# A change to a kernel

A Trainium2 kernel in raw Bass. Each change is traced through the code before it is run; then its result is given, and at the end why.

## The inputs

From the reference program:

~~~python
kernel_name = 'mk_flamingo_gated_d2_seqx_r4_e16a57'
~~~

The reference program's inputs, by name, type and shape:

~~~text
x: float32 [4, 1024, 256]
ctx_1024: float32 [4, 64, 256]
mask_Bx1x1xS2_bf1: bool [4, 1, 1, 64]
g_xattn: float32 [2]
g_ffn: float32 [2]
L0_xattn_Wq: float32 [256, 256]
L0_xattn_Wk: float32 [256, 256]
L0_xattn_Wv: float32 [256, 256]
L0_xattn_Wo: float32 [256, 256]
L0_ffn_input_ids: int32 [2, 128]
L0_ffn_gate_w: float32 [16, 256]
L0_ffn_gate_b: float32 [16]
L0_ffn_w13: float32 [16, 256, 256]
L0_ffn_w2: float32 [16, 256, 128]
L0_ffn_w13_s: float32 [256, 256]
L0_ffn_w2_s: float32 [256, 128]
L1_xattn_Wq: float32 [256, 256]
L1_xattn_Wkv: float32 [256, 512]
L1_xattn_Wout: float32 [256, 256]
L1_xattn_bout: float32 [256]
L1_ffn_weight: float32 [256, 256]
L1_ffn_ln_gamma: float32 [256]
L1_ffn_ln_beta: float32 [256]
~~~

## The kernel

This version passes the check below. Parts that the changes do not touch are left out, as marked.

~~~python
from contextlib import ExitStack
import concourse.bass as bass
from concourse import mybir
import numpy as np
ACT = mybir.ActivationFunctionType
ALU = mybir.AluOpType
AX = mybir.AxisListType
F32, F16, BF16 = mybir.dt.float32, mybir.dt.float16, mybir.dt.bfloat16
U8, U32 = mybir.dt.uint8, mybir.dt.uint32
RADD = bass.bass_isa.ReduceOp.add
RMAX = bass.bass_isa.ReduceOp.max
P = 128
B, L, D = 4, 1024, 256
CTX = 64
H, DH = 16, 16
KH = D // P
NT = B * L // P
CH = 512
TC = CH // P
# ... lines 20 to 24 left out
WS = 64.0
G = 4
NG = H // G
UNITS = B * NG
KEYS = CTX + L
KT = (KEYS + P - 1) // P
PARTS = 3
# ... lines 32 to 41 left out
class Ring:
# ... lines 43 to 46 left out
        self.by = [e for _, e in products]
# ... lines 48 to 51 left out
    def full(self, c, name):
        return c * len(self.names) + self.full_before + self.names.index(name) + 1
    def moved(self, c, name):
        at = self.names.index(name)
        e = self.by[at]
        return e, c * self.by.count(e) + self.moved_before[e] + self.by[:at + 1].count(e)
    def free(self, c, name):
        at = self.names.index(name)
# ... lines 60 to 64 left out
def hold(eng, sem, n, tick):
    eng.wait_ge(sem, n)
    eng.sem_inc(tick, 1)
class Order:
    def __init__(self, eng, sem, base):
        self.eng, self.sem, self.base, self.n = eng, sem, base, 0
    def mark(self, ins):
        self.n += 1
        ins.then_inc(self.sem, 1)
    def wait(self):
        self.eng.wait_ge(self.sem, self.base + self.n)
    def hold(self, tick):
        hold(self.eng, self.sem, self.base + self.n, tick)
def flamingo(nc, x, ctxT, mask, g_xattn, g_ffn, wqT0, wkT0, wvT0, woT0, gwT, gb, w13T, w2T, w13sT, w2sT,
             wq1, wkv1, wout1, bout1, wf, gamma1, beta1, out):
    q_parts = nc.dram_tensor("q_parts", [B, KH, 2, PARTS, G * DH, L], BF16, kind="Internal").ap()
    k_parts = nc.dram_tensor("k_parts", [B, KH, 2, PARTS, G * DH, KEYS], BF16, kind="Internal").ap()
    v_parts = nc.dram_tensor("v_parts", [UNITS, P, KT * G * 32], F32, kind="Internal").ap()
    with ExitStack() as ctx:
        def sb(name, shape, dt):
            return ctx.enter_context(nc.sbuf_tensor(name, shape, dt))
        ps = ctx.enter_context(nc.psum_tensor("ps", [P, 8, 512], F32))
        x_sb = sb("x_sb", [P, NT, D], F32)
        region0 = sb("region0", [P, NT * D], F32)
        region1 = sb("region1", [P, 13568], F32)
        region2 = sb("region2", [P, 13312], F32)
        small = sb("small", [P, 6656], F32)
        at = {}
        def view(region, name, shape, dt):
            size = 1
            for s in shape[1:]:
                size *= s
            words = size * mybir.dt.size(dt) // 4
            off = at.get(region.name, 0)
            at[region.name] = off + words
            assert off + words <= region.shape[1], (name, off + words)
            v = region[0:shape[0], off:off + words]
            if dt != F32:
                v = v.bitcast(dt)
            if len(shape) > 2:
                names = "abcd"[:len(shape) - 1]
                v = v.rearrange(f"p ({' '.join(names)}) -> p {' '.join(names)}",
                                **dict(zip(names[1:], shape[2:])))
            return v
        def reset(*regions):
            for r in regions:
                at[r.name] = 0
        s_tick = ctx.enter_context(nc.semaphore("tick"))
# ... lines 113 to 125 left out
        def tile_of(t):
            return x_sb[:, bass.ds(t, 1), :].rearrange("p a d -> p (a d)")
        LN_MARKS = 2
        def ln_vector(eng, order, c, eps, s_var, s_rstd, s_xn, free=None, dst=xn):
            for j in range(TC):
                ins = eng.bn_stats(stats[:, j, :], tile_of(c * TC + j))
            order.mark(ins)
            order.hold(s_tick)
            for j in range(TC):
                ins = eng.bn_aggr(mv[:, j, :], stats[:, j, :])
            order.mark(ins)
# ... lines 137 to 141 left out
            for j in range(TC):
                eng.tensor_scalar(dst[:, j, :], tile_of(c * TC + j), mv[:, j, 0:1], rstd[:, j:j + 1],
                                  ALU.subtract, ALU.mult).then_inc(s_xn, 1)
# ... lines 145 to 147 left out
        class Pe:
# ... lines 149 to 153 left out
            def wait_free(self, c, name):
                e, n = self.ring.free(c, name)
                self.eng.wait_ge(self.moved_sems[e], n)
# ... lines 157 to 159 left out
            def full(self, ins):
                ins.then_inc(self.full_sem, 1)
            def transpose_chunk(self, c, names, s_xn):
                for kh, name in enumerate(names):
# ... lines 164 to 169 left out
                    self.full(ins)
        def credit(ins, sem, n=1):
            ins.then_inc(sem, n)
        reset(region1, region2, small)
        kbd = view(region1, "kbd", [P, KH, B, 512], F32)
        prob = view(region1, "prob", [P, TC, H * CTX], F32)
        probT = view(region1, "probT", [P, H // 2, CH], F32)
        vbd = view(region1, "vbd", [P, B, H // 2 * 32], F32)
# ... lines 178 to 183 left out
        small_base = at["small"]
# ... lines 185 to 193 left out
        STAGES = 4
        stage = view(region0, "stage", [P, STAGES + 1, 3 * D], F32)
        with ExitStack() as sc:
            def sem(name):
                return sc.enter_context(nc.semaphore("p_" + name))
# ... lines 199 to 203 left out
            def _(sp):
                for dst, src in ((ctxT_sb, ctxT), (wkT_sb, wkT0), (wvT_sb, wvT0), (wqT_sb, wqT0), (woT_sb, woT0),
                                 (wf_sb[:], wf)):
                    sp.dma_start(dst, src.rearrange("(k p) n -> p k n", p=P)).then_inc(s_in, 16)
                sp.dma_start(mrow[0:1, :], mask.rearrange("b s -> (b s)").unsqueeze(0)).then_inc(s_in, 16)
                sp.wait_ge(s_in, 7 * 16)
# ... lines 210 to 257 left out
            def _(dve):
                order = Order(dve, s_self, 0)
                order.mark(nc.vector.memset(maskb[:], 0.0))
                dve.wait_ge(s_gate, 5 * 16 + 1)
                order.mark(nc.vector.tensor_scalar(boutb[:], boutb[:], tg[:, 1:2], None, ALU.mult))
                nc.vector.tensor_scalar(tgw[:], tg[:, 2:3], 1.0 / WS, None, ALU.mult)
                dve.wait_ge(s_in, 7 * 16)
                order.mark(nc.vector.tensor_scalar(mneg[0:1, :], mrow[0:1, :], -1.0, 3.0e38, ALU.add, ALU.mult))
                order.wait()
                order.mark(nc.vector.tensor_scalar(mneg[0:1, :], mneg[0:1, :], 10.0, None, ALU.mult))
# ... lines 268 to 272 left out
                order.mark(nc.vector.tensor_copy(kT_sb[:], ps[:, 0:KH, 0:B * CTX]))
                order.wait()
                dve.wait_ge(s_const, 1)
                for m in range(KH):
                    for j in range(8):
                        nc.vector.tensor_scalar(kbd[:, m, :, j * CTX:(j + 1) * CTX],
                                                kT_sb[:, m, :].rearrange("p (b k) -> p b k", b=B),
                                                bd[:, j:j + 1], None, ALU.mult)
                dve.wait_ge(s_v, B)
                for b in range(B):
                    for dup in range(2):
                        r = slice(64 * dup, 64 * dup + CTX)
# ... lines 285 to 287 left out
        at["small"] = small_base
# ... lines 289 to 295 left out
        junk = view(small, "junk", [P, 4], F32)
        with ExitStack() as sc:
            def sem(name):
                return sc.enter_context(nc.semaphore("a_" + name))
            queries = [("x0", "act"), ("x1", "act"), ("q0", "act"), ("q1", "act")]
            rest = [(f"pt{a}", "act") for a in range(8)] + [("oT0", "act"), ("oT1", "act"), ("o0", "dve"), ("o1", "dve")]
            CHUNKS, OF_ACT, OF_DVE = 2 * B, 14, 2
            ring_first = Ring(queries)
            ring = Ring(queries + rest, before=(4, 4, 0))
            ring_last = Ring(rest, before=(4 + (CHUNKS - 1) * 16, 4 + (CHUNKS - 1) * OF_ACT, (CHUNKS - 1) * OF_DVE))
            s_full, s_act, s_dve = sem("bank_full"), sem("act_moved"), sem("dve_moved")
            s_var, s_rstd, s_xn = sem("var"), sem("rstd"), sem("xn")
            s_scores, s_shift, s_exp, s_rsum, s_prob = (sem("scores"), sem("shifted"), sem("exp"), sem("rsum"), sem("prob"))
            s_self, s_vcur = sem("self"), sem("vcur")
            s_stage, s_high, s_staged = [sem(f"stage{i}") for i in range(STAGES + 1)], sem("high"), sem("staged")
# ... lines 311 to 314 left out
            def packed(t, k):
                return t[:, bass.ds(k, 1), :].rearrange("p a n -> p (a n)")
            @block.sync
            def _(sp):
                def load(at_, w13, w2):
                    sp.dma_start(stage[:, at_, 0:2 * D].rearrange("p (k n) -> p k n", k=KH),
                                 w13.rearrange("(k p) n -> p k n", p=P)).then_inc(s_stage[at_], 16)
                    sp.dma_start(stage[:, at_, 2 * D:3 * D], w2).then_inc(s_stage[at_], 16)
                load(STAGES, w13sT, w2sT)
                with sp.Fori(0, E // STAGES) as b:
                    for at_ in range(STAGES):
                        e = b * STAGES + at_
                        sp.wait_ge(s_staged, e + 1)
                        load(at_, w13T[:, bass.ds(e, 1), :].rearrange("p a n -> p (a n)"),
                             w2T[:, bass.ds(e, 1), :].rearrange("p a n -> p (a n)"))
# ... lines 330 to 335 left out
            def _(pool):
                def normalise(c):
                    for j in range(TC):
                        pool.wait_ge(s_rsum, c * TC + j + 1)
                        pr = prob[:, j, :].rearrange("p (h k) -> p h k", k=CTX)
                        nc.gpsimd.tensor_tensor(pr, pr, rsum[:, j, :].unsqueeze(2).to_broadcast([P, H, CTX]),
                                                ALU.mult).then_inc(s_prob, 1)
                def body(c, h, b, b_next, more):
                    if h == 0:
                        pool.wait_ge(s_act, c * OF_ACT + 4 + CREDIT)
                        nc.gpsimd.tensor_copy(vcur[:], vbd[:, bass.ds(b, 1), :].rearrange("p a n -> p (a n)")).then_inc(s_vcur, 1)
# ... lines 347 to 354 left out
            def _(act):
                credit(nc.scalar.activation(junk[:, 1:2], half[:, 0:1], ACT.Copy), s_act, CREDIT)
                def high(k, at_, n):
                    act.wait_ge(s_stage[at_], n * 32)
                    nc.scalar.activation(packed(w13h, k), stage[:, at_, 0:2 * D], ACT.Copy, scale=WS)
                    nc.scalar.activation(packed(w2h, k), stage[:, at_, 2 * D:3 * D], ACT.Copy, scale=WS).then_inc(s_high, 1)
                def move(rg, c, name, dst):
                    act.wait_ge(s_full, rg.full(c, name))
# ... lines 363 to 371 left out
                def move_probs(rg, c):
                    for a in range(8):
                        move(rg, c, f"pt{a}", probT[:, a, :])
# ... lines 375 to 377 left out
                def body(c, h, b, b_next, more):
                    move_queries(ring, c)
                    for expert in experts_beside(h, b):
                        high(*expert)
# ... lines 382 to 389 left out
                high(*SHARED)
                chunks(act, body)
                for expert in experts_beside(1, B - 1):
                    high(*expert)
# ... lines 394 to 396 left out
            def _(dve):
                credit(nc.vector.memset(junk[:, 2:3], 0.0), s_dve, CREDIT)
                credit(nc.vector.memset(junk[:, 3:4], 0.0), s_shift, 2)
                credit(nc.vector.memset(junk[:, 0:1], 0.0), s_staged, STAGES)
                def low(k, signal=True):
                    at_ = k[1]
                    dve.wait_ge(s_high, k[0] + 1)
                    nc.vector.scalar_tensor_tensor(out=packed(w13l, k[0]), in0=stage[:, at_, 0:2 * D], scalar=WS,
                                                   in1=packed(w13h, k[0]), op0=ALU.mult, op1=ALU.subtract)
                    ins = nc.vector.scalar_tensor_tensor(out=packed(w2l, k[0]), in0=stage[:, at_, 2 * D:3 * D], scalar=WS,
                                                         in1=packed(w2h, k[0]), op0=ALU.mult, op1=ALU.subtract)
                    if signal:
                        ins.then_inc(s_staged, 1)
                def shift(c, j, order):
# ... lines 411 to 413 left out
                    order.mark(nc.vector.tensor_reduce(nmx[:, j, :], s3, AX.X, ALU.max, negate=True))
# ... lines 415 to 418 left out
                def row_sum(c, j, order):
                    dve.wait_ge(s_exp, c * TC + j + 1)
                    order.mark(nc.vector.tensor_reduce(sums[:, j, :], prob[:, j, :].rearrange("p (h k) -> p h k", k=CTX),
# ... lines 422 to 424 left out
                def add(rg, period, c):
                    for k in range(2):
                        dve.wait_ge(s_full, rg.full(period, f"o{k}"))
                        xt = x_sb[:, bass.ds(c * TC + 2 * k, 2), :].rearrange("p t d -> p (t d)")
                        nc.vector.scalar_tensor_tensor(out=xt, in0=ps[:, rg.bank(f"o{k}"), :], scalar=tg[:, 0:1],
                                                       in1=xt, op0=ALU.mult, op1=ALU.add).then_inc(s_dve, 1)
# ... lines 431 to 439 left out
                def body(c, h, b, b_next, more):
                    order = Order(dve, s_self, c * EACH + FIRST)
                    if more:
                        ln_vector(nc.vector, order, c + 2, 1e-5, s_var, s_rstd, s_xn, free=(s_full, ring.full(c, "x1")))
# ... lines 444 to 448 left out
                ln_vector(nc.vector, order, 1, 1e-5, s_var, s_rstd, s_xn, free=(s_full, ring_first.full(0, "x1")))
# ... lines 450 to 457 left out
            def _(eng):
                sems = (s_full, s_act, s_dve)
                pe_first, pe, pe_last = (Pe(nc.tensor, rg, sems) for rg in (ring_first, ring, ring_last))
                def queries_of(pe, period, c):
                    for kh in range(KH):
# ... lines 463 to 468 left out
                        pe.full(ins)
                    for m in range(KH):
# ... lines 471 to 476 left out
                        pe.full(ins)
                def scores(c, b, j):
                    eng.wait_ge(s_shift, c * TC + j + 1)
                    for m in range(KH):
                        o = ps[:, 2 * (j % 2) + m, :]
                        nc.tensor.matmul(o, onesb[:], maskb[:, bass.ds(b, 1), :].rearrange("p a n -> p (a n)"),
                                         start=True, stop=False)
                        ins = nc.tensor.matmul(o, qT[:, m, j * P:(j + 1) * P],
                                               kbd[:, m, bass.ds(b, 1), :].rearrange("p a n -> p (a n)"),
                                               start=False, stop=True)
                    ins.then_inc(s_scores, 1)
                def transposed_probs(pe, period, c):
# ... lines 489 to 505 stand in the diff
                    for m in range(KH):
                        pe.wait_free(period, f"oT{m}")
                        pe.wait_moved(period, f"pt{4 * m + 3}")
                        for j in range(4):
                            a = 4 * m + j
                            ins = nc.tensor.matmul(pe.slot(f"oT{m}")[32 * j:32 * j + 32, :], vcur[:, a * 32:(a + 1) * 32],
                                                   probT[:, a, :], start=True, stop=True)
                        pe.full(ins)
                def outputs(pe, period):
                    pe.wait_moved(period, "oT1")
                    for k in range(2):
                        pe.wait_free(period, f"o{k}")
# ... lines 518 to 522 left out
                        pe.full(ins)
# ... lines 524 to 543 left out
        reset(region1, small)
        selE = view(region1, "selE", [P, E, P], BF16)
        s_buf = view(region1, "s_buf", [P, 2, CH], F32)
        t_buf = view(region1, "t_buf", [P, 2, CH], F32)
        h_buf = view(region1, "h_buf", [P, 2, CH], F32)
        hh = view(region1, "hh", [P, 2, CH], F16)
        hl = view(region1, "hl", [P, 2, CH], F16)
        zeros = view(region1, "zeros", [P, CH], BF16)
        xh = view(region1, "xh", [P, KH, 2 * CH], F16)
        xl = view(region1, "xl", [P, KH, 2 * CH], F16)
        cT = view(region1, "cT", [P, 2 * CH], BF16)
# ... lines 555 to 573 left out
        cparts = view(small, "cparts", [P, PARTS * E], BF16)
        junk = view(small, "junk", [P, 4], F32)
# ... lines 576 to 578 left out
        ct_early, ct_ps = (ps[0:PARTS * E, bank, D + 2 * E:D + 2 * E + P // 2].bitcast(BF16) for bank in (0, 3))
        with ExitStack() as sc:
            def sem(name):
                return sc.enter_context(nc.semaphore("e_" + name))
# ... lines 583 to 592 left out
            def slot(f):
                return bass.ds((f % (2 * TC)) * P, P)
# ... lines 595 to 603 left out
            def _(sp):
                sp.dma_start(gw_sb[:], gwT.rearrange("(k p) n -> p k n", p=P)).then_inc(s_in, 16)
                sp.dma_start(gbb[:], gb.partition_broadcast(P)).then_inc(s_in, 16)
                sp.wait_ge(s_in, 32)
            @block.gpsimd
            def _(pool):
# ... lines 610 to 615 left out
                for part in range(PARTS):
                    pool.wait_ge(s_const, 3 + part)
                    nc.gpsimd.affine_select(out=selE[:], in_=selE[:], compare_op=ALU.not_equal, fill=1.0, base=-E * part,
# ... lines 619 to 625 left out
            def _(act):
                act.wait_ge(s_const, 6)
                credit(nc.scalar.activation(junk[:, 1:2], half[:, 0:1], ACT.Copy), s_cT, 1)
                def high(f):
                    act.wait_ge(s_xT, f + 1)
                    nc.scalar.activation(xh[:, :, slot(f)], xT_ps, ACT.Copy).then_inc(s_xh, 1)
                def move_comb(f, src=ct_ps):
                    act.wait_ge(s_ct, f + 1)
                    nc.scalar.activation(cT[0:PARTS * E, slot(f)], src, ACT.Copy).then_inc(s_cT, 1)
                def silu(c, k, par):
                    act.wait_ge(s_gu, c * NE + k + 1)
                    nc.scalar.activation(s_buf[:, par, :], ps[:, 4 + 2 * par, :], ACT.Silu, scale=1.0 / WS).then_inc(s_silu, 1)
                def tile(f, begins, finishes):
                    if begins:
                        high(f)
                    if finishes:
                        move_comb(f - 1, ct_early)
                def chunk(c, route):
                    silu(c, 0, 0)
                    with act.Fori(0, TC) as t:
                        f, k = (c + 1) * TC + t, PER * t + 1
                        silu(c, k, 1)
                        if route:
                            high(f)
# ... lines 650 to 655 left out
            def _(dve):
                credit(nc.vector.memset(junk[:, 3:4], 0.0), s_yread, 1)
                credit(nc.vector.memset(junk[:, 2:3], 0.0), s_t, 1)
                dve.wait_ge(s_in, 32)
                dve.wait_ge(s_const, 6)
                nc.vector.tensor_scalar(gwh[:], gw_sb[:], WS, None, ALU.mult).then_inc(s_gw, 1)
                dve.wait_ge(s_gw, 1)
                nc.vector.scalar_tensor_tensor(out=gwl[:], in0=gw_sb[:], scalar=WS, in1=gwh[:], op0=ALU.mult,
                                               op1=ALU.subtract).then_inc(s_gw, 1)
                def norm(f):
                    order = Order(dve, s_norm, f * 2)
                    order.mark(nc.vector.bn_stats(stats[:, 0, :], tile_of(f)))
                    order.hold(s_tick)
                    order.mark(nc.vector.bn_aggr(mv[:, 0, :], stats[:, 0, :]))
# ... lines 670 to 672 left out
                    nc.vector.tensor_scalar(xn[:, 0, :], tile_of(f), mv[:, 0, 0:1], rstd[:, 0:1],
                                            ALU.subtract, ALU.mult).then_inc(s_xn, 1)
# ... lines 675 to 677 left out
                def negate(f):
                    dve.wait_ge(s_lg, f + 1)
                    nc.vector.tensor_scalar(nlg[:], lg_ps, -1.0 / WS, None, ALU.mult).then_inc(s_nlg, 1)
                def choose(f):
                    order = Order(dve, s_front, f * FRONT)
                    def step(ins):
                        order.mark(ins)
# ... lines 685 to 688 left out
                    order.mark(nc.vector.tensor_tensor(biased[:], sg[:], gbb[:], ALU.add))
                    order.hold(s_tick)
                    order.mark(nc.vector.max(top[:], biased[:]))
                    order.hold(s_tick)
# ... lines 693 to 697 left out
                def weigh(f):
                    order = Order(dve, s_front, f * FRONT + CHOOSE)
                    def step(ins):
                        order.mark(ins)
                        order.wait()
                    step(nc.vector.tensor_reduce(chosen[:], eq[:].rearrange("p r e -> p e r"), AX.X, ALU.add))
                    step(nc.vector.tensor_tensor(comb[:], chosen[:], sg[:], ALU.mult))
                    step(nc.vector.tensor_reduce(csum[:, 0:1], comb[:], AX.X, ALU.add))
                    step(nc.vector.reciprocal(csum[:, 1:2], csum[:, 0:1]))
                    step(nc.vector.tensor_scalar(comb[:], comb[:], csum[:, 1:2], ROUTE_SCALE, ALU.mult, ALU.mult))
# ... lines 708 to 713 left out
                def hidden(c, k, par):
# ... lines 715 to 717 left out
                    if not (isinstance(k, int) and k == 0):
                        t = t_buf[:, par, :]
                        nc.vector.tensor_tensor(t, ps[:, CB, :], s_buf[:, par, :], ALU.mult).then_inc(s_t, 1)
                        dve.wait_ge(s_t, c * E + k + 1)
                    order.mark(nc.vector.scalar_tensor_tensor(out=h_buf[:, par, :], in0=ps[:, 5 + 2 * par, :],
                                                              scalar=1.0 / WS, in1=t, op0=ALU.mult, op1=ALU.mult))
                    order.wait()
                    order.mark(nc.vector.tensor_copy(hh[:, par, :], h_buf[:, par, :]))
# ... lines 726 to 736 left out
                def chunk(c, route):
# ... lines 738 to 745 left out
                    xt = x_sb[:, bass.ds(c * TC, TC), :].rearrange("p t d -> p (t d)")
                    nc.vector.scalar_tensor_tensor(out=xt, in0=ps[:, 0:2, :].rearrange("p a n -> p (a n)"), scalar=tgw[:, 0:1],
                                                   in1=xt, op0=ALU.mult, op1=ALU.add).then_inc(s_yread, 1)
                chunks(dve, tile, chunk)
            @block.tensor
            def _(pe):
# ... lines 752 to 766 left out
                def comb_transposed(f, dst=ct_ps):
                    hold(pe, s_cp, f + 1, s_tick)
                    nc.tensor.transpose(dst, cparts[:], identb[:]).then_inc(s_ct, 1)
                def gate_up(c, k, par):
                    def w(t, kh, half_):
                        return t[:, bass.ds(k, 1), kh * D + half_ * P:kh * D + half_ * P + P].rearrange("p a n -> p (a n)")
                    cols = bass.ds((c % 2) * CH, CH)
                    for half_ in range(2):
                        o = ps[:, 4 + 2 * par + half_, :]
                        n = 0
                        for kh in range(KH):
                            for wt, xt in ((w13h, xh), (w13h, xl), (w13l, xh)):
                                ins = nc.tensor.matmul(o, w(wt, kh, half_), xt[:, kh, cols], start=n == 0, stop=n == 5)
                                n += 1
                    if not (isinstance(k, int) and k == 0):
                        pe.wait_ge(s_t, c * E + k)
                        ins = nc.tensor.matmul(ps[:, CB, :], selE[:, bass.ds(k - 1, 1), :].rearrange("p a n -> p (a n)"),
                                               cT[:, cols], start=True, stop=True)
                    ins.then_inc(s_gu, 1)
                def down(c, k, par, last=False):
                    pe.wait_ge(s_h, c * NE + k + 1)
                    for j in range(TC):
                        o = ps[:, j // 2, (j % 2) * D:(j % 2 + 1) * D]
                        for n, (ht, wt) in enumerate(((hh, w2h), (hh, w2l), (hl, w2h))):
                            ins = nc.tensor.matmul(o, ht[:, par, j * P:(j + 1) * P],
                                                   wt[:, bass.ds(k, 1), :].rearrange("p a n -> p (a n)"),
# ... lines 793 to 803 left out
                def chunk(c, route):
# ... lines 805 to 809 left out
                    with pe.Fori(0, TC) as t:
                        f, k = (c + 1) * TC + t, PER * t + 1
                        for i in range(PER):
                            gate_up(c, k + i, (1 + i) % 2)
                            if i == 1 and route:
                                logits(f)
                            down(c, k + i - 1, i % 2)
                            if i == 0 and route:
                                pe.wait_ge(s_cT, f + 1)
                                transposes(f)
                            if i == PER - 1 and route:
                                comb_transposed(f)
# ... lines 822 to 829 stand in the diff
        wout_sb = view(region2, "wout", [P, KH, D], F32)
        region2_base = at["region2"]
        w_sb = view(region2, "w", [P, KH, 3 * D], F32)
        wh = view(region2, "wh", [P, KH, 3 * D], F16)
        wl = view(region2, "wl", [P, KH, 3 * D], F16)
        c_sb = view(region2, "c", [P, KH, B * CTX], F32)
        ch = view(region2, "ch", [P, KH, B * CTX], F16)
        cl = view(region2, "cl", [P, KH, B * CTX], F16)
        rest = view(small, "rest", [P, 2, CH], F32)
        xn_halves = (xn, view(small, "xn_half1", [P, TC, D], F32))
        junk = view(small, "junk", [P, 4], F32)
        KCH = ((0, CH), (CH, CH), (2 * CH, CTX))
        VT = ((0, 2), (2, 2), (4, 2), (6, 1), (7, 1), (8, 1))
        with ExitStack() as sc:
            def sem(name):
                return sc.enter_context(nc.semaphore("r_" + name))
            QN = [f"q{m}{h}" for h in range(2) for m in range(KH)]
            KN = [f"k{m}{n}" for n in range(3) for m in range(KH)]
            ring = Ring([(f"x{k}{h}", "dve") for h in range(2) for k in range(KH)] + [(n, "dve") for n in QN + KN] +
                        [(f"v{n}", "act") for n in range(len(VT))])
            N_ACT, N_SPLIT = len(VT), len(QN + KN)
# ... lines 851 to 860 stand in the diff
                for dst, src in ((w_sb[:, :, 0:D], wq1), (w_sb[:, :, D:3 * D], wkv1), (c_sb, ctxT), (wout_sb, wout1)):
# ... lines 862 to 880 stand in the diff
                def context(b):
                    pool.wait_ge(s_act, b * N_ACT + CREDIT)
                    nc.gpsimd.tensor_copy(xch[:, :, 0:CTX], ch[:, :, bass.ds(b * CTX, CTX)])
                    nc.gpsimd.tensor_copy(xcl[:, :, 0:CTX], cl[:, :, bass.ds(b * CTX, CTX)]).then_inc(s_ctx, 1)
                for h in range(2):
                    ln_pool(nc.gpsimd, h, s_var, s_rstd)
                pool.wait_ge(s_wsplit, 1)
                with pool.Fori(0, B - 1) as b:
                    context(b)
                    for h in range(2):
                        ln_pool(nc.gpsimd, (b + 1) * 2 + h, s_var, s_rstd)
                context(B - 1)
            @block.scalar
            def _(act):
                credit(nc.scalar.activation(junk[:, 1:2], half[:, 0:1], ACT.Copy), s_act, CREDIT)
                act.wait_ge(s_const, 2)
                act.wait_ge(s_in, 4 * 16)
                nc.scalar.activation(wh[:], w_sb[:], ACT.Copy, scale=WS)
                nc.scalar.activation(ch[:], c_sb[:], ACT.Copy).then_inc(s_whigh, 1)
                with act.Fori(0, B) as b:
                    for h in range(2):
                        for k in range(KH):
# ... lines 903 to 915 stand in the diff
                        nc.scalar.activation(vs[0:rows, t0:t0 + nt, :, 0:DH],
                                             ps[0:rows, ring.bank(f"v{n}"), 0:nt * D].rearrange("p (t h d) -> p t h d", t=nt, d=DH),
                                             ACT.Copy, scale=1.0 / WS).then_inc(s_act, 1)
            @block.vector
            def _(dve):
                credit(nc.vector.memset(junk[:, 2:3], 0.0), s_dve, CREDIT)
                def batch(b, more):
                    order = Order(dve, s_self, b * SELF + 2 * LN_MARKS)
                    for h in range(2):
                        for k in range(KH):
                            dve.wait_ge(s_xhigh, b * 2 * KH + h * KH + k + 1)
                            cols = slice(CTX + h * CH, CTX + (h + 1) * CH)
                            nc.vector.tensor_tensor(xcl[:, k, cols], ps[:, ring.bank(f"x{k}{h}"), :], xch[:, k, cols],
                                                    ALU.subtract).then_inc(s_dve, 1)
# ... lines 930 to 944 stand in the diff
                            ln_vector(nc.vector, order, (b + 1) * 2 + h, 1e-5, s_var, s_rstd, s_xn, dst=xn_halves[h])
                    assert not more or order.n == SELF
                order = Order(dve, s_self, 0)
                for h in range(2):
                    ln_vector(nc.vector, order, h, 1e-5, s_var, s_rstd, s_xn, dst=xn_halves[h])
                dve.wait_ge(s_whigh, 1)
                nc.vector.scalar_tensor_tensor(out=wl[:], in0=w_sb[:], scalar=WS, in1=wh[:], op0=ALU.mult, op1=ALU.subtract)
                nc.vector.tensor_tensor(cl[:], c_sb[:], ch[:], ALU.subtract).then_inc(s_wsplit, 1)
                with dve.Fori(0, B - 1) as b:
                    batch(b, True)
                batch(B - 1, False)
            @block.tensor
            def _(eng):
                pe = Pe(nc.tensor, ring, (s_full, s_act, s_dve))
                with eng.Fori(0, B) as b:
                    for h in range(2):
                        for k in range(KH):
# ... lines 962 to 967 left out
                            pe.full(ins)
                    pe.wait_moved(b, "x11")
                    eng.wait_ge(s_wsplit, 1)
                    for name in QN + KN:
                        m, n = int(name[1]), int(name[2])
                        off, size = KCH[n]
# ... lines 974 to 976 left out
                        w0, x0 = (0, CTX + off) if name[0] == "q" else (D, off)
                        n = 0
                        for kh in range(KH):
                            for wt, xt in ((wh, xch), (wh, xcl), (wl, xch)):
                                ins = nc.tensor.matmul(pe.slot(name)[:, 0:size], wt[:, kh, w0 + m * P:w0 + (m + 1) * P],
                                                       xt[:, kh, x0:x0 + size], start=n == 0, stop=n == 5)
                                n += 1
                        pe.full(ins)
                    for n, (t0, nt) in enumerate(VT):
                        pe.wait_free(b, f"v{n}")
                        for t in range(t0, t0 + nt):
                            rows = min(P, KEYS - t * P)
# ... lines 989 to 995 left out
                        pe.full(ins)
        reset(region1, small)
        at["region2"] = region2_base
        at["region0"] = 0
        o_norm = view(region0, "o_norm", [P, UNITS, L // P, G * DH], F32)
        NBUF = 3
        qa = view(region1, "qa", [P, NBUF, G, L], BF16)
        ka = view(region1, "ka", [P, NBUF, G, KEYS], BF16)
        vg = view(region2, "vg", [P, NBUF, KT * G * 32], F32)
        pT = view(region2, "pT", [P, 2, G, CH], F32)
        oTs = view(small, "oTs", [P, L], F32)
        mTs = view(small, "mTs", [PARTS * G, L], BF16)
        diag = view(small, "diag", [P, G * P], BF16)
        nmp = view(small, "nmp", [P, L // P, G, 3], F32)
        nm = view(small, "nm", [P, L // P, G], F32)
        nrest = view(small, "nrest", [P, L // P, G], F32)
        mparts = view(small, "mparts", [P, L // P, PARTS * G], BF16)
        rc = view(small, "rc", [P, 2, TC * G], F32)
        junk = view(small, "junk", [P, 4], F32)
        S_BANKS, O_BANK = (0, 1, 6), 7
        FREE = len(S_BANKS)
        MR = STACK + PARTS
        S_SHARE, MT_SHARE = 0.86, 0.94
        s_list = []
        for qt in range(L // P):
            n = CTX + qt * P
            if n * G <= CH:
                s_list.append((qt, 0, G, 0, n, 1))
            elif n * 2 <= CH:
                s_list += [(qt, h, 2, 0, n, 1) for h in (0, 2)]
            elif n <= CH:
                s_list += [(qt, h, 1, 0, n, 1) for h in range(G)]
            else:
                s_list += [(qt, h, 1, i * n // 2, n // 2, 1 + i) for h in range(G) for i in range(2)]
            s_list.append((qt, 0, G, n, P, 0))
# ... lines 1031 to 1069 left out
        with ExitStack() as sc:
            def sem(name):
                return sc.enter_context(nc.semaphore("c_" + name))
# ... lines 1073 to 1088 left out
            def _(sp):
                def load(v, buf):
                    for slot in range(6):
                        r = slice(slot * DH, (slot + 1) * DH)
                        for dst, dram, part in ((qa, q_parts, Q_SLOTS[slot]), (ka, k_parts, K_SLOTS[slot])):
                            src = dram.rearrange("b k a c r n -> (b k a) c r n")[bass.ds(v, 1), part]
                            sp.dma_start(dst[r, buf], src.rearrange("x (h d) n -> d (x h) n", d=DH)).then_inc(s_load[buf], 16)
                    sp.dma_start(vg[:, buf], v_parts[bass.ds(v, 1)].rearrange("x p n -> p (x n)")).then_inc(s_load[buf], 16)
                def maxima(n_read, buf):
                    sp.wait_ge(s_sread, n_read)
                    sp.dma_start(qa[STACK:MR, buf], mTs[:, :]).then_inc(s_mrow, 16)
# ... lines 1100 to 1103 left out
                def body(u, r, load_too):
                    if load_too:
                        sp.wait_ge(s_pv, u * len(steps) + 2)
                        load(u + 2, (r + 2) % NBUF)
                    maxima(u * N_RING + N_FIRST + FREE + mt_at, (r + 1) % NBUF)
                with sp.Fori(0, TRIPLES - 1) as i:
# ... lines 1110 to 1114 left out
            def _(pool):
                credit(nc.gpsimd.memset(junk[:, 0:1], 0.0), s_pv, 2)
                nc.gpsimd.memset(diag[:], 0.0).then_inc(s_const, 1)
                pool.wait_ge(s_const, 2)
                nc.gpsimd.affine_select(out=diag[:], in_=diag[:], compare_op=ALU.is_ge, fill=-BIG, base=0,
                                        pattern=[[0, G], [-1, P]], channel_multiplier=1).then_inc(s_const, 1)
                with pool.Fori(0, 2 * B) as c:
                    xt = x_sb[:, bass.ds(c * TC, TC), :]
                    nc.gpsimd.tensor_tensor(xt, xt, boutb[:].unsqueeze(1).to_broadcast([P, TC, D]), ALU.add)
                def body(u, r, i):
                    n = 0
                    for k, (hf, kt, q0, nq, on_diag) in enumerate(steps):
# ... lines 1127 to 1129 left out
                        hold(pool, s_exp, u * len(t_list) + 2 + last + 1, s_tick)
                        rows = min(P, KEYS - kt * P)
# ... lines 1132 to 1134 left out
                        nc.gpsimd.affine_select(out=t, in_=t, compare_op=ALU.is_ge, fill=0.0, base=r0,
                                                pattern=[[0, G], [1, w]], channel_multiplier=-1).then_inc(s_diag, 1)
# ... lines 1137 to 1139 left out
            def _(act):
                credit(nc.scalar.activation(junk[:, 1:2], half[:, 0:1], ACT.Copy), s_exp, 2)
                credit(nc.scalar.activation(junk[:, 3:4], half[:, 0:1], ACT.Copy), s_omoved, 1)
# ... lines 1143 to 1145 left out
                def body(u, r, i):
                    for n, (k, h0) in enumerate(t_list):
# ... lines 1148 to 1150 left out
                        rows = min(P, KEYS - kt * P)
# ... lines 1152 to 1164 left out
            def _(dve):
                credit(nc.vector.memset(junk[:, 2:3], 0.0), s_sread, FREE)
                nc.vector.memset(ka[STACK:MR], 1.0).then_inc(s_const, 1)
                def consume(base, marks, items, u, first=N_FIRST):
                    order = Order(dve, s_self, marks)
                    n = 0
                    for kind, i in items:
# ... lines 1172 to 1175 left out
                        if kind == "S":
# ... lines 1177 to 1180 left out
                            if i == len(s_list) - 1:
                                dve.wait_ge(s_sread, base + n + 1 + FREE)
                                nc.vector.tensor_reduce(nm[:, 0:4], nmp[:, 0:4, :, 0:2], AX.X, ALU.max, negate=True)
                                order.mark(nc.vector.tensor_reduce(nm[:, 4:8], nmp[:, 4:8, :, :], AX.X, ALU.max, negate=True))
                                order.wait()
                                order.mark(nc.vector.tensor_copy(mparts[:, :, 0:G], nm[:]))
                                order.wait()
                                order.mark(nc.vector.tensor_tensor(nrest[:], nm[:], mparts[:, :, 0:G], ALU.subtract))
                                order.wait()
                                order.mark(nc.vector.tensor_copy(mparts[:, :, G:2 * G], nrest[:]))
                                order.wait()
                                nc.vector.tensor_tensor(mparts[:, :, 2 * G:3 * G], nrest[:], mparts[:, :, G:2 * G],
                                                        ALU.subtract).then_inc(s_mp, 1)
                        elif kind == "mT":
                            nc.vector.tensor_copy(mTs[:, :], bank[0:PARTS * G, :].bitcast(BF16)).then_inc(s_sread, 1)
                        else:
                            o3 = bank.rearrange("p (t c) -> p t c", c=32)
                            order.mark(nc.vector.reciprocal(rc[:, i], o3[:, :, DH]))
                            order.wait()
                            nc.vector.tensor_tensor(
                                o_norm[:, bass.ds(u, 1), 4 * i:4 * i + 4, :].rearrange("p a t (h d) -> p (a t h) d", d=DH),
                                o3[:, :, 0:DH], rc[:, i].unsqueeze(2).to_broadcast([P, TC * G, DH]),
                                ALU.mult).then_inc(s_sread, 1)
# ... lines 1204 to 1211 left out
            def _(pe):
                def run(items, base, u, buf, third, nxt, first=N_FIRST):
                    n = 0
                    for kind, i in items:
# ... lines 1216 to 1231 left out
                        elif kind == "mT":
                            pe.wait_ge(s_mp, 1 if u is None else u + 2)
                            for qt in range(L // P):
                                ins = nc.tensor.transpose(bank[0:PARTS * G, qt * P // 2:(qt + 1) * P // 2].bitcast(BF16),
# ... lines 1236 to 1243 left out
                        elif kind == "T":
                            k, h0 = t_list[i]
                            hf, kt, q0, nq, _ = steps[k]
                            rows = min(P, KEYS - kt * P)
# ... lines 1248 to 1250 left out
                            for h in range(2 if nq > CH // 2 else G):
# ... lines 1252 to 1258 left out
                        else:
                            k = i
                            hf, kt, q0, nq, on_diag = steps[k]
                            rows = min(P, KEYS - kt * P)
# ... lines 1263 to 1265 left out
                            if on_diag:
                                hold(pe, s_diag, u * n_diag + sum(st[4] for st in steps[:k + 1]), s_tick)
                            else:
                                pe.wait_ge(s_exp, u * len(t_list) + 2 + last + 1)
                            for h in range(G):
                                ins = nc.tensor.matmul(ps[32 * h:32 * h + 32, O_BANK, q0 - hf * CH:q0 - hf * CH + nq],
                                                       vg[0:rows, buf, (kt * G + h) * 32:(kt * G + h + 1) * 32],
# ... lines 1273 to 1286 left out
        reset(region1, small)
        xgT = view(region1, "xgT", [P, KH, B * L], F32)
# ... lines 1289 to 1291 left out
        junk = view(small, "junk", [P, 4], F32)
        with ExitStack() as sc:
            def sem(name):
                return sc.enter_context(nc.semaphore("o_" + name))
# ... lines 1296 to 1316 left out
            def _(act):
                credit(nc.scalar.activation(junk[:, 1:2], half[:, 0:1], ACT.Copy), s_act, CREDIT)
                def gather(b, h):
                    nc.scalar.activation(onc[:].rearrange("p t (g c) -> p g t c", g=NG),
                                         o_norm[:, bass.ds(b * NG, NG), TC * h:TC * h + TC, :], ACT.Copy).then_inc(s_onc, 1)
                def move_w(rg, period, h):
                    for k in range(KH):
                        act.wait_ge(s_full, rg.full(period, f"w{k}{h}"))
                        nc.scalar.activation(onT[:, k, :], ps[:, rg.bank(f"w{k}{h}"), :], ACT.Copy).then_inc(s_act, 1)
                def move_x(rg, period, names, c):
                    for k, name in enumerate(names):
                        act.wait_ge(s_full, rg.full(period, name))
                        nc.scalar.activation(xgT[:, k, bass.ds(c * CH, CH)], ps[:, rg.bank(name), :], ACT.Identity,
# ... lines 1330 to 1341 left out
            def _(dve):
                credit(nc.vector.memset(junk[:, 2:3], 0.0), s_dve, CREDIT)
                def add(rg, period, h, c):
                    for k in range(2):
                        dve.wait_ge(s_full, rg.full(period, f"o{k}{h}"))
                        xt = x_sb[:, bass.ds(c * TC + 2 * k, 2), :].rearrange("p t d -> p (t d)")
                        nc.vector.scalar_tensor_tensor(out=xt, in0=ps[:, rg.bank(f"o{k}{h}"), :], scalar=tg[:, 1:2],
                                                       in1=xt, op0=ALU.mult, op1=ALU.add).then_inc(s_dve, 1)
                    hold(dve, s_dve, rg.moved(period, f"o1{h}")[1], s_tick)
                def largest(rg, period, name, c):
                    dve.wait_ge(s_act, rg.moved(period, name)[1])
                    nc.vector.tensor_reduce(gmx[:, bass.ds(c, 1)], xgT[:, :, bass.ds(c * CH, CH)], AX.XY, ALU.max,
# ... lines 1354 to 1356 left out
                def body(rg, period, h, c, more):
                    add(rg, period, h, c + 1)
                    ln_vector(nc.vector, Order(dve, s_self, (c + 1) * LN_MARKS), c + 1, 1e-3, s_var, s_rstd, s_xn,
                              free=(s_full, rg.full(period, f"x1{h}")))
# ... lines 1361 to 1402 left out
        with ExitStack() as sc:
            def sem(name):
                return sc.enter_context(nc.semaphore("f_" + name))
            s_self, s_part, s_all, s_xq, s_y, s_added, s_out = (sem("self"), sem("part"), sem("all"), sem("xq"), sem("y"),
# ... lines 1407 to 1414 left out
            def _(dve):
# ... lines 1416 to 1442 left out
                def add(c, h):
                    dve.wait_ge(s_y, c + 1)
                    xt = x_sb[:, bass.ds(c * TC, TC), :].rearrange("p t d -> p (t d)")
                    nc.vector.scalar_tensor_tensor(out=xt, in0=ps[:, 2 * h:2 * h + 2, :].rearrange("p a n -> p (a n)"),
                                                   scalar=sc1[:, 6:7], in1=xt, op0=ALU.mult, op1=ALU.add).then_inc(s_added, 1)
# ... lines 1448 to 1469 left out
            def _(sp):
                with sp.Fori(0, 2 * B) as c:
                    sp.wait_ge(s_added, c + 1)
                    sp.dma_start(out[bass.ds(c * CH, CH), :].rearrange("(t p) d -> p t d", p=P),
                                 x_sb[:, bass.ds(c * TC, TC), :]).then_inc(s_out, 16)
                sp.wait_ge(s_out, 2 * B * 16)
# ... lines 1476 to 1482 left out
    ins = {
        "x": a["x"].reshape(B * L, D),
        "ctxT": t(a["ctx_1024"].reshape(B * CTX, D)),
        "mask": a["mask_Bx1x1xS2_bf1"].reshape(B, CTX).view(np.uint8),
        "g_xattn": a["g_xattn"], "g_ffn": a["g_ffn"],
        "wqT0": t(a["L0_xattn_Wq"]), "wkT0": t(a["L0_xattn_Wk"]), "wvT0": t(a["L0_xattn_Wv"]), "woT0": t(a["L0_xattn_Wo"]),
# ... lines 1489 to 1504 left out
~~~

## The check

Each version is built for the chip and then run in the instruction-level simulator with its race detector on. The run must end, and the outputs must be finite and agree with the reference within bounds. A version can fail by a data race, a semaphore race, a deadlock, NaN or inf, wrong values, a read of memory that it has not written, or a refusal by the build. The simulator fills memory that was never written with NaN and refuses most reads of bytes that still belong to an earlier tile. The race detector takes semaphore waits and drains, with what follows from them, as order. Queue order serves between TensorE's matmuls and transposes, except in the row-tile case below; on another engine it does not order a compute instruction's write after an earlier compute instruction's read, whatever the distance. It also counts as data races, when nothing orders them, two engines on one PSUM bank and 32-partition quadrant, reads included; two matmuls from different row tiles of one tiling mode into one bank and quadrant; and two Pool instructions in which different Q7 cores both read or both write the same 16 partitions, the cores being counted from each operand's start partition. A wait on an engine's compute instruction covers its earlier compute instructions. Most reads of SBUF or PSUM bytes last written under another tensor's name are refused, padding included.

## Change 1, to the kernel above

~~~diff
--- before.py
+++ after.py
@@ -489,17 +489,11 @@
                     def transpose(a, j):
                         return nc.tensor.transpose(pe.slot(f"pt{a}")[:, j * P:(j + 1) * P],
                                                    prob[:, j, a * P:(a + 1) * P], ident[:])
-                    for a in range(4):
-                        pe.wait_free(period, f"pt{a}")
-                    for j in range(TC):
-                        eng.wait_ge(s_prob, c * TC + j + 1)
-                        for a in range(4):
-                            ins = transpose(a, j)
-                            if j == TC - 1:
-                                pe.full(ins)
-                    for a in range(4, 8):
+                    for a in range(8):
                         pe.wait_free(period, f"pt{a}")
                         for j in range(TC):
+                            if a == 0:
+                                eng.wait_ge(s_prob, c * TC + j + 1)
                             ins = transpose(a, j)
                         pe.full(ins)
                 def values(pe, period):
@@ -822,8 +816,9 @@
                     down(c, E, 0, last=True).then_inc(s_y, 1)
                 chunks(pe, tile, chunk)
         reset(region1, region2, small)
-        qp = view(region1, "qp", [P, PARTS, KH, L], BF16)
-        kp = view(region1, "kp", [P, PARTS, KH, KEYS], BF16)
+        at["region0"] = 0
+        qp = view(region0, "qp", [P, 2 * PARTS, KH, L], BF16)
+        kp = view(region1, "kp", [P, 2 * PARTS, KH, KEYS], BF16)
         vs = view(region1, "vs", [P, KT, H, 32], F32)
         xch = view(region1, "xch", [P, KH, KEYS], F16)
         xcl = view(region1, "xcl", [P, KH, KEYS], F16)
@@ -851,10 +846,13 @@
             s_full, s_act, s_dve = sem("bank_full"), sem("act_moved"), sem("dve_moved")
             s_var, s_rstd, s_xn = sem("var"), sem("rstd"), sem("xn")
             s_in, s_ctx, s_const, s_self = sem("in"), sem("ctx"), sem("const"), sem("self")
-            s_high, s_parts, s_stored = sem("high"), sem("parts"), sem("stored")
+            s_high, s_parts, s_pstored, s_vstored = sem("high"), sem("parts"), sem("parts_stored"), sem("values_stored")
             s_whigh, s_wsplit, s_xhigh = sem("weights_high"), sem("weights_split"), sem("x_high")
             SELF = 2 * LN_MARKS + N_SPLIT
-            STORES = 2 * 2 * PARTS + NG
+            P_STORES, V_STORES = 2 * 2 * PARTS * 16, NG * 16
+            def part_of(name, b, part, m, cols):
+                t = qp if name[0] == "q" else kp
+                return t[:, bass.ds((b % 2) * PARTS + part, 1), m, cols].rearrange("p x n -> p (x n)")
             block = sc.enter_context(nc.Block())
             @block.sync
             def _(sp):
@@ -862,19 +860,23 @@
                     sp.dma_start(dst, src.rearrange("(k p) n -> p k n", p=P)).then_inc(s_in, 16)
                 with sp.Fori(0, B) as b:
                     sp.wait_ge(s_parts, (b + 1) * N_SPLIT)
+                    sp.wait_ge(s_pstored, (b + 1) * P_STORES)
                     for parts, dram in ((qp, q_parts), (kp, k_parts)):
                         for part in range(PARTS):
                             for a in range(2):
                                 sp.dma_start(dram[bass.ds(b, 1), :, a, part].rearrange("x k r n -> r (x k) n"),
-                                             parts[64 * a:64 * a + 64, part, :, :]).then_inc(s_stored, 16)
+                                             parts[64 * a:64 * a + 64, bass.ds((b % 2) * PARTS + part, 1), :, :]
+                                             .rearrange("r x k n -> r (x k) n")).then_inc(s_pstored, 16)
                     sp.wait_ge(s_act, (b + 1) * N_ACT + CREDIT)
                     for g in range(NG):
                         sp.dma_start(v_parts[bass.ds(b * NG + g, 1), :, :].rearrange("x p n -> p (x n)"),
-                                     vs[:, :, G * g:G * g + G, :]).then_inc(s_stored, 16)
-                sp.wait_ge(s_stored, B * STORES * 16 + 1)
+                                     vs[:, :, G * g:G * g + G, :]).then_inc(s_vstored, 16)
+                sp.wait_ge(s_pstored, (B + 1) * P_STORES)
+                sp.wait_ge(s_vstored, B * V_STORES + 1)
             @block.gpsimd
             def _(pool):
-                credit(nc.gpsimd.memset(junk[:, 0:1], 0.0), s_stored, 1)
+                credit(nc.gpsimd.memset(junk[:, 0:1], 0.0), s_vstored, 1)
+                credit(nc.gpsimd.memset(junk[:, 3:4], 0.0), s_pstored, P_STORES)
                 nc.gpsimd.memset(vs[:, KT - 1], 0.0).then_inc(s_const, 1)
                 pool.wait_ge(s_const, 1)
                 nc.gpsimd.memset(vs[:, :, :, DH:32], 1.0).then_inc(s_const, 1)
@@ -903,13 +905,14 @@
                             act.wait_ge(s_full, ring.full(b, f"x{k}{h}"))
                             nc.scalar.activation(xch[:, k, CTX + h * CH:CTX + (h + 1) * CH], ps[:, ring.bank(f"x{k}{h}"), :],
                                                  ACT.Copy).then_inc(s_xhigh, 1)
-                    act.wait_ge(s_stored, b * STORES * 16 + 1)
+                    act.wait_ge(s_pstored, b * P_STORES + 1)
                     for name in QN + KN:
                         m, n = int(name[1]), int(name[2])
                         off, size = KCH[n]
                         act.wait_ge(s_full, ring.full(b, name))
-                        nc.scalar.activation((qp if name[0] == "q" else kp)[:, 0, m, off:off + size],
+                        nc.scalar.activation(part_of(name, b, 0, m, slice(off, off + size)),
                                              ps[:, ring.bank(name), 0:size], ACT.Copy, scale=1.0 / WS).then_inc(s_high, 1)
+                    act.wait_ge(s_vstored, b * V_STORES + 1)
                     for n, (t0, nt) in enumerate(VT):
                         rows = P if t0 < KT - 1 else KEYS - (KT - 1) * P
                         act.wait_ge(s_full, ring.full(b, f"v{n}"))
@@ -930,15 +933,15 @@
                     for i, name in enumerate(QN + KN):
                         m, n = int(name[1]), int(name[2])
                         off, size = KCH[n]
-                        parts = (qp if name[0] == "q" else kp)[:, :, m, off:off + size]
+                        parts = [part_of(name, b, part, m, slice(off, off + size)) for part in range(PARTS)]
                         dve.wait_ge(s_high, b * N_SPLIT + i + 1)
                         nc.vector.scalar_tensor_tensor(out=rest[:, i % 2, 0:size], in0=ps[:, ring.bank(name), 0:size],
-                                                       scalar=1.0 / WS, in1=parts[:, 0], op0=ALU.mult,
+                                                       scalar=1.0 / WS, in1=parts[0], op0=ALU.mult,
                                                        op1=ALU.subtract).then_inc(s_dve, 1)
                         dve.wait_ge(s_dve, ring.moved(b, name)[1])
-                        order.mark(nc.vector.tensor_copy(parts[:, 1], rest[:, i % 2, 0:size]))
+                        order.mark(nc.vector.tensor_copy(parts[1], rest[:, i % 2, 0:size]))
                         order.wait()
-                        nc.vector.tensor_tensor(parts[:, 2], rest[:, i % 2, 0:size], parts[:, 1],
+                        nc.vector.tensor_tensor(parts[2], rest[:, i % 2, 0:size], parts[1],
                                                 ALU.subtract).then_inc(s_parts, 1)
                     if more:
                         for h in range(2):
~~~

### Trace

1. Hunks in order.
 - `transposed_probs`: two loops over `a` become one. Touches the pt banks, `s_prob` and `s_full`.
 - Views: `qp` moves to region0, and `qp` and `kp` grow to 2*PARTS planes in region1's and region0's storage.
 - Semaphores: `s_stored` splits into `s_pstored` and `s_vstored`, with `P_STORES`, `V_STORES` and the helper `part_of`.
 - SP: a new wait on `s_pstored`, plane index `(b % 2) * PARTS + part`, two final waits.
 - Pool: credits of 1 to `s_vstored` and `P_STORES` to `s_pstored`, the latter on a memset of `junk[:, 3:4]`.
 - ACT: part 0 is written through `part_of`, behind `act.wait_ge(s_pstored, b * P_STORES + 1)`. The value copies sit behind `s_vstored`.
 - DVE: `parts` becomes a list of three slices.

2. Transposes. For a=0 the PE waits `c*TC+1` up to `c*TC+4` on `s_prob`. For a=1..7 there is no further wait, but the queue has already passed `c*TC+4`, so all four `prob` tiles are normalised. Each `pt{a}` bank is preceded by its own `wait_free`. Previously pt0..pt3 were all claimed first, so the new claims for pt1..pt3 come later, never earlier. The `pe.full` increments still come as pt0, pt1, ... pt7, matching `ring.full`. ACT moves them in the same order. A cycle would need a pt claim that waits for a later pt to be full; claims and fulls now alternate in ring order, so this merge adds none. The bank map is left out, but each bank keeps its own claim.

3. Space. `qp` is 6*2*1024 BF16 = 24576 bytes per partition = 6144 words, against region0's 32*256 = 8192. In region1: `kp` 6*2*1088/2 = 6528 words; `vs` 9*16*32 = 4608; `xch` and `xcl` 1088 each. The sum is 13312 words = 53248 bytes, against 13568 words = 54272 bytes. It fits with 1024 bytes over.

4. Does region0 hold something live? `stage` takes its first 5*768 = 3840 words, and its last reader is the `a_` block. `o_norm` later is 16*8*64 = 8192 words, the whole region, and the `o_` block runs `ln_vector` into `xn` beside it, so `xn`, `stats` and `mv` cannot live there. The expert weights are kept by `reset(region1, small)`, which preserves region2. No live data shows up in region0. Every access goes through the one tensor `region0`, so the name rule is met. `o_norm` writes follow the SP's final waits and the block's end.

5. Shapes. `part_of` gives [P,1,n] folded to [P,n], with n = 512 or 64. The DMA source is [64,1,2,1024] folded to [64,2,1024] for `qp`, with 1088 in place of 1024 for `kp`, its partitions in dim 0 only. `(b % 2)` on a loop register has a counterpart in `slot(f)`. ACT writing BF16 SBUF from PSUM and DVE with one PSUM input are legal. For `batch(B - 1, False)`, b=3 gives planes 3..5. `junk[:, 3:4]` is not used by another engine in this block: ACT has column 1, DVE column 2, Pool column 0.

6. First values. `P_STORES` = 12*16 = 192 and `V_STORES` = 64. Pool credits 192 to `s_pstored`. SP at b=0 waits 192, which only the credit can supply, then issues twelve DMAs of 16. At b=1 SP waits 384 = credit + all of batch 0. At b=2 it waits 576, at b=3 768; the final wait is 5*192 = 960, the exact total. These waits are each full counts, so they name one set of increments.

7. `s_vstored`: the credit is 1. ACT waits 1, 65, 129, 193; SP ends at 257. At b=1, 65 is the credit plus the four stores of batch 0, nothing else having been issued. SP issues batch 1's value stores only after ACT's batch 1 copies, which lie behind that wait. This one closes exactly.

8. ACT on `s_pstored`. b=0: threshold 1. The only increment possible is the credit, since SP's stores need `s_parts` at N_SPLIT, which follows ACT's own batch 0 copies. That is unambiguous.
 b=1: threshold 193. The credit brings 192, so one more unit is needed, and it comes from batch 0's twelve DMAs, all issued without a wait between them. Which increment lifts the semaphore past 192? The Trainium skill's DMA page states that completion is not FIFO per issuing engine, and that two DMAs through the same engine are not ordered. So any of the twelve can be the one that satisfies this wait.

9. Does that ambiguity damage data? At b=1 ACT and DVE write planes 3..5, while batch 0's DMAs read planes 0..2. No overlap. At b=2 the threshold is 385; batch 0's full set gives 384 with the credit. Batch 1's stores are issued only after SP's `sp.wait_ge(s_pstored, (b + 1) * P_STORES)` at 384, so reaching 385 implies that batch 0 has been read out. ACT may then rewrite slot 0, and DVE's parts 1 and 2 follow through `s_high`. At b=3 the threshold 577 likewise implies batch 1. The values would come out right on any schedule.

10. But the check counts a wait that different increments can meet. At b=2 the 385th unit can come from any of batch 1's twelve unordered stores, and at b=3 from any of batch 2's. The exact counts for "batch b-2 stored" would be 192*b, which is 192, 384 and 576; the `+ 1` goes into the next batch's open set. Under the old code the credit was 1, so `b * STORES * 16 + 1` was exactly all preceding stores. With a credit of 192 the same offset no longer names a complete set.

11. Could a later line order those increments before ACT's wait? SP's next wait on the semaphore, 384 at b=1, comes after `s_parts` reaches 2*N_SPLIT, hence after ACT's wait has passed. Nothing before ACT's wait orders the twelve. The ambiguity stays open at b=1.

12. Deadlock question. ACT at b=1 needs one completed store of batch 0. SP issues those once `s_parts` reaches N_SPLIT, from DVE's batch 0 work, which does not depend on ACT's batch 1. SP then waits for `s_act` of batch 0's values, which ACT finished before. At b=2, ACT needs one batch 1 part store, which waits for batch 1 parts and the 384. Both are reachable. No cycle.

13. DVE. `parts[1]` is written after `rest`, ordered by `dve.wait_ge(s_dve, ...)`; `parts[2]` reads `parts[1]` after `order.wait()`. Part 0 is read after `s_high`. `order.mark` still fires once per name, so SELF holds. SP's `s_parts` wait precedes the stores.

14. Weighing. Space, shapes, buffer reuse and liveness close. The one open place is `act.wait_ge(s_pstored, b * P_STORES + 1)`, first ambiguous at b=1 on every schedule. Data stays correct, so the expected report is a semaphore race. The remaining doubt is whether the detector treats stores from one queue as ordered in completion.

Verdict before the run: it fails with a semaphore race (chance of passing: 23 in 100).

### Result

The version failed with a semaphore race.

~~~text
SemaphoreRace: Activation (I-3885) waits for semaphore $166 r_parts_stored >= 193, which can be met by SP (I-3631) (incremented it to 208) and also by SP (I-3756) (incremented it to 384): on hardware the wait may pass after either.
~~~

## Trying a fix

Step 8 found it. `r_parts_stored >= 193` is ACT's wait at b=1; 208 is the credit of 192 plus one store of batch 0, and 384 is all twelve. Only the credit is needed there, so it must supply the `+ 1`, with SP's thresholds raised alike.

~~~diff
--- before.py
+++ after.py
@@ -861,5 +861,5 @@
                 with sp.Fori(0, B) as b:
                     sp.wait_ge(s_parts, (b + 1) * N_SPLIT)
-                    sp.wait_ge(s_pstored, (b + 1) * P_STORES)
+                    sp.wait_ge(s_pstored, (b + 1) * P_STORES + 1)
                     for parts, dram in ((qp, q_parts), (kp, k_parts)):
                         for part in range(PARTS):
@@ -872,10 +872,10 @@
                         sp.dma_start(v_parts[bass.ds(b * NG + g, 1), :, :].rearrange("x p n -> p (x n)"),
                                      vs[:, :, G * g:G * g + G, :]).then_inc(s_vstored, 16)
-                sp.wait_ge(s_pstored, (B + 1) * P_STORES)
+                sp.wait_ge(s_pstored, (B + 1) * P_STORES + 1)
                 sp.wait_ge(s_vstored, B * V_STORES + 1)
             @block.gpsimd
             def _(pool):
                 credit(nc.gpsimd.memset(junk[:, 0:1], 0.0), s_vstored, 1)
-                credit(nc.gpsimd.memset(junk[:, 3:4], 0.0), s_pstored, P_STORES)
+                credit(nc.gpsimd.memset(junk[:, 3:4], 0.0), s_pstored, P_STORES + 1)
                 nc.gpsimd.memset(vs[:, KT - 1], 0.0).then_inc(s_const, 1)
                 pool.wait_ge(s_const, 1)
~~~

ACT's thresholds 1 and 193 are met by the credit alone, 385 by it plus batch 0, and 577 by batch 1 as well. SP waits for those same full counts before issuing the next stores, so uncounted increments are ordered after counted ones. SP ends at 961, the exact total. Slot reuse stays protected and no cycle appears. The remaining risk is a fault hidden behind the first, likely in left-out lines around the merged transposes. Chance of passing: 85 in 100.

The patched version passed the check.

The run confirms the raised credit and SP's raised waits together; no hunk was tested alone, and the patched version was not run on a chip. The patch cures the fault and gives up no overlap: ACT's wait on `s_pstored` at b=1 needs no store. The cause's "must supply the `+ 1`" is too strong: dropping ACT's `+ 1` would also name full counts, untried here. The feared hidden fault, a guess at left-out lines, did not show.

## Why change 1 failed

The check's rule decides: an increment that a wait did not count is safe when it is ordered after the wait, or after the increments that the wait counted. Batch 0's other stores are ordered after neither, as the Trainium skill's DMA page says that completion is not FIFO per issuing engine. Before the change, the credit of 1 made ACT's offset exact: every earlier store was counted, and the next ones followed ACT's own writes.

On a chip the code shows no harm. At b=1 ACT and DVE write planes 3..5 while the open stores read 0..2. At b=2 a value of 385 implies SP had passed 384, all of batch 0. Only the checker objects.

The trace in hindsight. Steps 8 to 11 decided it, and they hold. Step 12 asks too much when it says that ACT at b=1 needs one completed store: one unit is enough, and on a chip, by the Trainium skill's DMA page, each DMA engine of a store posts its own unit, so the wait may pass before any store is complete. Its finding of no cycle stands. The result settles the doubt left in step 14 for this wait: the detector does not take the increments of batch 0's stores, all from one queue, as ordered. Step 2 rested partly on the left-out bank map, and step 4 inferred where `xn`, `stats` and `mv` lie; the patched version keeps both changes and passed. Step 9's claim that the data stays right is argued from the code, not run on a chip.

To carry over. When a DMA-completion semaphore gets an initial credit for double buffering, check every wait on it again: an increment that the wait does not count is safe when it is ordered after the wait or after the increments that it counts. A threshold one unit past the credit plus whole batches breaks this when the next batch's unordered stores can be issued before the wait passes.
